# A change to a kernel

A Trainium2 kernel in raw Bass. Each change is traced through the code before it is run; then its result is given, and at the end why.

## The inputs

From the reference program:

~~~python
kernel_name = 'mk_macaron_d1_jaxref_r8_57b42b'
~~~

The reference program's inputs, by name, type and shape:

~~~text
L0_attn_x: float32 [32, 256, 128]
L0_attn_W_qk: float32 [128, 256]
L0_attn_b_qk: float32 [256]
L0_attn_W_v: float32 [128, 256]
L0_attn_b_v: float32 [256]
L0_attn_W_g: float32 [128, 256]
L0_attn_b_g: float32 [256]
L0_attn_W_o: float32 [256, 128]
L0_attn_b_o: float32 [128]
L0_ffn_Wfc_s: float32 [128, 512]
L0_ffn_bfc_s: float32 [512]
L0_ffn_Wproj_s: float32 [512, 128]
L0_ffn_bproj_s: float32 [128]
L0_ffn_Wr: float32 [128, 8]
L0_ffn_Wfc: float32 [8, 128, 512]
L0_ffn_bfc: float32 [8, 512]
L0_ffn_Wproj: float32 [8, 512, 128]
L0_ffn_bproj: float32 [8, 128]
~~~

## The kernel

This version passes the check below. Parts that the changes do not touch are left out, as marked.

~~~python
import math
from contextlib import ExitStack
import numpy as np
import concourse.bass as bass
from concourse import mybir
F32 = mybir.dt.float32
F32R = mybir.dt.float32r
U32 = mybir.dt.uint32
I32 = mybir.dt.int32
ALU = mybir.AluOpType
ACT = mybir.ActivationFunctionType
AX = mybir.AxisListType
ds = bass.ds
P = 128
SEQ = 256
TB = SEQ // P
HEADS, KD, VD = 16, 8, 16
VB = HEADS * VD
HID = 512
NE = 8
EX = NE + 1
JOB = 512
SUB = JOB // P
CH = HID // P
TOKENS = 32 * SEQ
SEQS = TOKENS // SEQ
BLOCKS = TOKENS // P
HALF = BLOCKS // 2
TILES = TOKENS // JOB
GRAIN = JOB // 2
MOST = TOKENS // 2 // GRAIN
PAIR_JOBS = NE // 2
HALF_JOBS = -(-(TOKENS // GRAIN + NE - 1) // 2)
ENTRIES = HALF_JOBS + PAIR_JOBS
JOBS = 2 * HALF_JOBS
LN_EPS = 1e-5
RMS_EPS = float(np.finfo(np.float32).eps)
DENOM_LO, DENOM_HI = 1.0, 50000.0
UP_RING, G_RING = 3, 8
PAIRS = HEADS // 2
QUADS, A_RING = HEADS // 4, 2
ROUTE, PLACE = 12, 42
HALF_TILES = TILES // 2
UP_SETS, STAGES = 3, 3
TURN_AT, SPLIT_AT, COUNT_AT, PLACE_AT = 1, 4, 15, 17
ROUTING_STEPS = {12: 4, 13: 5, 14: 5, 16: 1, 18: 12, 19: 12, 20: 12}
SHARED_FIRST = (16, 13)
CAUSAL = 3 * P
ROW = 2 * HID
C_ID, C_BEFORE, C_IOTA = 0, P, 2 * P
C_LOWER = C_IOTA + NE
C_FULL = C_LOWER + NE * NE
C_EVEN = C_FULL + MOST
C_ENTRY = C_EVEN + PAIR_JOBS
C_END = C_ENTRY + 2 * ENTRIES
def job_order():
    shared = [("shared", t) for t in range(TILES)]
    pairs, whole = ([[("routed", HALF_JOBS * half + k) for k in ks] for half in range(2)]
                    for ks in (range(PAIR_JOBS), range(PAIR_JOBS, HALF_JOBS)))
    routed_order = []
    for half in range(2):
        for i, pair in enumerate(pairs[half]):
            routed_order += [pair] + whole[half][3 * i:3 * i + 3]
        routed_order += whole[half][3 * PAIR_JOBS:]
    assert sorted(routed_order) == sorted(pairs[0] + whole[0] + pairs[1] + whole[1])
    jobs, routed_before, shared_before, sets_before = [], 0, 0, 0
    for layer in range(2):
        order = shared[:SHARED_FIRST[layer]] + routed_order + shared[SHARED_FIRST[layer]:]
        for at, (kind, k) in enumerate(order):
            routed = kind == "routed"
            pair = routed and k % HALF_JOBS < PAIR_JOBS
            sets = range(sets_before, sets_before + (2 if pair else 1 if routed else 0))
            entry = ENTRIES * (k // HALF_JOBS) + (2 * (k % HALF_JOBS) if pair else k % HALF_JOBS + PAIR_JOBS)
            jobs.append({"n": len(jobs), "layer": layer, "routed": routed, "k": k, "half": k // HALF_JOBS if routed else None,
                         "first": at == 0, "last": at == len(order) - 1, "ordinal": routed_before if routed else shared_before,
                         "pair": pair, "sets": sets, "entry": entry})
            routed_before += routed
            shared_before += not routed
            sets_before += len(sets)
    return jobs
def set_users(jobs):
    return {s: (job, i) for job in jobs for i, s in enumerate(job["sets"])}
def down_schedule(jobs):
    users, slots, last = set_users(jobs), {}, -1
    for s, (job, i) in sorted(users.items()):
        free = users[s - 2][0]["n"] + 2 if s >= 2 else 0
        at = min(max(job["n"], free, last + (i > 0)), job["n"] + 1)
        assert at >= free
        slots.setdefault(at, []).append(s)
        last = at
    return slots
def ffn_programs(nc, m):
    sb, pb, sem = m["placed"]("ffn", m["region"]), m["bank"], m["sem"]
    jobs = job_order()
    of_layer = [[job for job in jobs if job["layer"] == layer] for layer in range(2)]
    routed_jobs = [job for job in jobs if job["routed"]]
    users, down_slots = set_users(jobs), down_schedule(jobs)
    x, w_hi, w_lo, ident = m["x"], m["w_hi"], m["w_lo"], m["ident"][:]
    slot, gate, ring, wr, biases = m["slot"], m["gate"], m["ring"], m["wr"], m["biases"]
    eps, half_neg, euler, egap = m["eps"], m["half_neg"], m["euler"], m["egap"]
    xn = sb("xn", [P, BLOCKS, P])
    again = m["placed"]("ffn_again", m["region"])
    w_up = [again("w_up2", [P, 2, HID], F32R)]
    w_down = [sb("w_down0", [P, 2, HID], F32R), again("w_down1", [P, 2, HID], F32R)]
    big_odd = again("big1", [P, 4 * JOB])
    w_up = [sb(f"w_up{i}", [P, 2, HID], F32R) for i in range(2)] + w_up
    big_even = m["placed"]("ffn_big", m["region"] + 4 * (BLOCKS * P + 6 * HID))("big0", [P, 4 * JOB])
    h = [sb(f"h{i}", [P, 2 * JOB]) for i in range(4)]
    const, ones = sb("const", [P, C_END]), sb("ones", [P, P])
    before = const[:, C_BEFORE:C_BEFORE + P]
    xf = [sb(f"xf{i}", [P, JOB]) for i in range(2)]
    xj = [sb(f"xj{i}", [P, SUB, P]) for i in range(2)]
    stats = [sb(f"stats{i}", [P, SUB, 6]) for i in range(2)]
    mv = [sb(f"mv{i}", [P, SUB, 2]) for i in range(2)]
    veps, rstd = sb("veps", [P, SUB]), [sb(f"rstd{i}", [P, SUB]) for i in range(2)]
    mv1, veps1, rstd1, shifted = sb("mv1", [P, HALF, 2]), *(sb(n, [P, HALF]) for n in ("veps1", "rstd1", "shifted"))
    logits = sb("logits", [P, HALF, NE])
    gap, egap1 = sb("gap", [P, BLOCKS]), sb("egap1", [P, BLOCKS])
    best = [sb(f"best{i}", [P, HALF]) for i in range(2)]
    number, total, counts = sb("number", [P, HALF]), sb("total", [P, NE]), sb("counts", [P, NE])
    parts_of, start, end = (sb(n, [P, 2, NE]) for n in ("parts_of", "start", "end"))
    first_slot, whole_slots, shift = (sb(n, [P, NE]) for n in ("first_slot", "whole_slots", "shift"))
    pairs, above = sb("pairs", [P, 2, NE, NE]), sb("above", [P, PAIR_JOBS])
    pad, over, slot_f = sb("pad", [P, 1]), sb("over", [P, ENTRIES]), sb("slot_f", [P, BLOCKS])
    expert, table = sb("expert", [P, ENTRIES]), sb("table", [P, 2 * ENTRIES], I32)
    x_hi, x_lo = sb("x_hi", [P, JOB], F32R), sb("x_lo", [P, JOB], F32R)
    h_hi = [sb(f"h_hi{i}", [P, 2 * JOB], F32R) for i in range(2)]
    h_lo = [sb(f"h_lo{i}", [P, 2 * JOB], F32R) for i in range(2)]
    bias_up = [sb(f"bias_up{i}", [P, CH]) for i in range(UP_SETS)]
    bias_down = [sb(f"bias_down{i}", [P, 1]) for i in range(2)]
    y_sb, y_rows = xf[0], sb("y_rows", [P, SUB, P])
    staging = m["placed"]("ffn_stage", m["region"] + 4 * BLOCKS * P)
    stage = [staging(f"stage{i}", [P, ROW])[:] for i in range(STAGES)]
    up_ps = [pb(i) for i in range(UP_RING)]
    y_ps, t_ps, b_ps = pb(3), pb(4), pb(5)
    turn_ps, r_ps = pb(6), pb(7)
    logits_ps, counts_ps, total_ps = r_ps[:, 0:HALF * NE], r_ps[0:BLOCKS, HALF * NE:HALF * NE + NE], r_ps[:, HALF * NE + NE:HALF * NE + 2 * NE]
    loaded_x = [sem(f"loaded_x{i}") for i in range(3)]
    loaded_small, loaded_const = sem("loaded_small"), sem("loaded_const")
    loaded_w = [sem(f"loaded_w{i}") for i in range(STAGES)]
    w_hi_done, w_lo_done = sem("w_hi_done"), sem("w_lo_done")
    cleared, stored, preset = [sem(f"cleared{i}") for i in range(2)], sem("stored"), sem("preset")
    var_eps1, rstd1_done, shift_done = sem("var_eps1"), sem("rstd1_done"), sem("shift_done")
    stats_step, var_eps, rstd_done, xn_done = sem("stats_step"), sem("var_eps"), sem("rstd_done"), sem("xn_done")
    xn_turned, xf_done, logits_done = sem("xn_turned"), sem("xf_done"), sem("logits_done")
    route, gap_done, egap_done, gate_step = sem("route"), sem("gap_done"), sem("egap_done"), sem("gate_step")
    counted, placed, totalled = sem("counted"), sem("placed"), sem("totalled")
    table_done, slots_done = sem("table_done"), sem("slots_done")
    x_loaded = [sem(f"x_loaded{i}") for i in range(2)]
    x_turned, x_hi_done, x_lo_done = sem("x_turned"), sem("x_hi_done"), sem("x_lo_done")
    up_ready, down_ready = [sem(f"up_ready{i}") for i in range(UP_SETS)], sem("down_ready")
    up_done, gelu_done, hi_done, lo_done = sem("up_done"), sem("gelu_done"), sem("hi_done"), sem("lo_done")
    down_half, y_taken, y_turned = sem("down_half"), sem("y_taken"), sem("y_turned")
    rows_done, y_stored, x_updated = sem("rows_done"), m["y_stored"], sem("x_updated")
    scattered, gathered, combined = [sem(f"scattered{i}") for i in range(2)], m["gathered"], sem("combined")
    STATS = 2 * SUB
    counted_here = {"updates": 0, "combined": 0}
    def rows_of(dram, job):
        at = SUB * (job["k"] % HALF_JOBS)
        return dram[job["half"]][:, at:at + SUB, :]
    def up_weights_at(s):
        return 48 * (s // UP_SETS + 1)
    def norms_over(layer):
        return {"scattered": 16 * BLOCKS * (layer + 1), "turned": JOBS * layer + TILES * layer + HALF_TILES}
    def gathers(layer, half):
        first = BLOCKS * (2 * layer + half)
        return range(first, first + BLOCKS)
    def block_and_choice(k):
        return k // BLOCKS % 2 * HALF + k % BLOCKS // 2, k % 2
    def sync_const(sp):
        sp.dma_start(const[:], m["const_dram"]).then_inc(loaded_const, 16)
    def sync_load(sp):
        sp.dma_start(x[:, 0:2 * SUB, :], m["x_dram"][:, 0:2 * SUB, :]).then_inc(loaded_x[0], 16)
        sp.dma_start(ident, m["ident_dram"]).then_inc(loaded_small, 16)
        sync_const(sp)
        for dst, src in ((wr[:], m["wr_dram"]), (biases[:], m["bias_dram"])):
            sp.dma_start(dst, src).then_inc(loaded_small, 16)
        sp.dma_start(x[:, 2 * SUB:HALF, :], m["x_dram"][:, 2 * SUB:HALF, :]).then_inc(loaded_x[1], 16)
        sync_weights(sp, 0)
        sp.dma_start(x[:, HALF:, :], m["x_dram"][:, HALF:, :]).then_inc(loaded_x[2], 16)
        sync_clear(sp, 0)
        for e in range(1, STAGES):
            sync_weights(sp, e)
        sync_clear(sp, 1)
        for e in range(STAGES, EX):
            sync_weights(sp, e)
        sp.wait_ge(w_lo_done, EX)
    def sync_weights(sp, e):
        if e >= STAGES:
            sp.wait_ge(w_lo_done, e - STAGES + 1)
        up, down = m["w_dram"][e]
        sp.dma_start(stage[e % STAGES][:, 0:HID], up).then_inc(loaded_w[e % STAGES], 16)
        sp.dma_start(stage[e % STAGES][:, HID:].rearrange("p (c n) -> p c n", c=CH), down).then_inc(loaded_w[e % STAGES], 16)
    def sync_clear(sp, half):
        if half == 0:
            sp.wait_ge(preset, 2)
        for t in range(HALF_JOBS):
            sp.dma_start(m["x_slots"][half][:, SUB * t:SUB * (t + 1), :], y_rows[:]).then_inc(cleared[half], 16)
    def load_job(sp, job):
        ordinal = job["ordinal"]
        if ordinal >= 2:
            sp.wait_ge(x_turned, routed_jobs[ordinal - 2]["n"] + 1)
        sp.wait_ge(scattered[job["half"]], 16 * BLOCKS * (job["layer"] + 1))
        sp.dma_start(xj[ordinal % 2][:], rows_of(m["x_slots"], job)).then_inc(x_loaded[ordinal % 2], 16)
    def place_up(sp, job):
        sp.wait_ge(table_done, 2 * job["layer"] + job["half"] + 1)
        for at, s in enumerate(job["sets"]):
            e = sp.value_load(table[0:1, job["entry"] + at:job["entry"] + at + 1], min_val=1, max_val=NE)
            if s >= UP_SETS:
                sp.wait_ge(gelu_done, CH * (users[s - UP_SETS][0]["n"] + 1))
            if s % UP_SETS == 2:
                sp.wait_ge(scattered[0], norms_over(job["layer"])["scattered"])
                sp.wait_ge(x_turned, norms_over(job["layer"])["turned"])
            for i, part in enumerate((w_hi, w_lo)):
                sp.dma_start(w_up[s % UP_SETS][:, i, :].bitcast(F32), part[:, ds(e, 1), 0:HID].squeeze(1).bitcast(F32))\
                  .then_inc(up_ready[s % UP_SETS], 16)
            sp.dma_start(bias_up[s % UP_SETS][:], biases[:, ds(e, 1), 0:CH].squeeze(1)).then_inc(up_ready[s % UP_SETS], 16)
    def sync_jobs(sp, layer):
        for job in of_layer[layer]:
            if job["routed"]:
                load_job(sp, job)
                place_up(sp, job)
    def sync_store(sp, half):
        for t in range(half * TILES // 2, (half + 1) * TILES // 2):
            sp.wait_ge(combined, gathers(1, half)[0] + 2 * SUB * (t - half * TILES // 2 + 1))
            sp.wait_ge(x_updated, TILES + t + 1)
            sp.dma_start(m["out_dram"][:, SUB * t:SUB * (t + 1), :], x[:, SUB * t:SUB * (t + 1), :]).then_inc(stored, 16)
    def sync_end(sp):
        sp.wait_ge(stored, 16 * TILES)
        for half in range(2):
            sp.wait_ge(cleared[half], 16 * HALF_JOBS)
        sp.wait_ge(y_stored, 16 * 2 * JOBS)
    def turn_rows(pe, layer, t):
        at = TILES * layer + t
        pe.wait_ge(xn_done, SUB * (at + 1))
        in_head = t < HALF_TILES
        back = 2 if in_head else 1
        if at >= back:
            pe.wait_ge(xf_done, at - back + 1)
        if t == HALF_TILES:
            pe.wait_ge(slots_done, 2 * layer + 1)
        bank = t_ps if in_head and t % 2 == 0 else turn_ps
        for j in range(SUB):
            last = pe.transpose(bank[:, j * P:(j + 1) * P], xn[:, SUB * t + j, :], ident)
        last.then_inc(xn_turned, 1)
    def score_rows(pe, layer, t):
        pe.wait_ge(xf_done, TILES * layer + t + 1)
        if t == HALF_TILES:
            pe.wait_ge(route, PLACE * 2 * layer + ROUTE + 3)
        for j in range(SUB):
            cols = slice((SUB * (t % HALF_TILES) + j) * NE, (SUB * (t % HALF_TILES) + j + 1) * NE)
            last = pe.matmul(logits_ps[:, cols], xf[t % 2 if t < HALF_TILES else 1][:, j * P:(j + 1) * P], wr[:], start=True, stop=True)
        last.then_inc(logits_done, 1)
    def count_rows(pe, q):
        chosen = chosen_of(q)
        pe.wait_ge(loaded_const, 16 * (q // 2 + 1))
        pe.wait_ge(route, PLACE * q + ROUTE)
        for e in range(NE):
            last = pe.matmul(counts_ps[:, e:e + 1], chosen[:, e, :], ones[:, 0:1], start=True, stop=True)
        last.then_inc(counted, 1)
    def place_rows(pe, q):
        chosen, ahead = chosen_of(q), ahead_of(q)
        pe.wait_ge(route, PLACE * q + ROUTE + 2)
        pe.matmul(total_ps, ones[0:BLOCKS, :], counts[0:BLOCKS, :], start=True, stop=True).then_inc(totalled, 1)
        pe.matmul(turn_ps, before, chosen.rearrange("p e c -> p (e c)"), start=True, stop=False)
        pe.matmul(turn_ps, ones[0:BLOCKS, :], ahead.rearrange("p e c -> p (e c)"), start=False, stop=True).then_inc(placed, 1)
    def tensor_route(pe, layer):
        if layer == 0:
            pe.wait_ge(loaded_small, 48)
        for t in range(HALF_TILES):
            turn_rows(pe, layer, t)
            if t:
                score_rows(pe, layer, t - 1)
        score_rows(pe, layer, HALF_TILES - 1)
        count_rows(pe, 2 * layer)
        place_rows(pe, 2 * layer)
    def tensor_between(pe, layer, i):
        t = HALF_TILES + i - TURN_AT
        if HALF_TILES <= t - 1 < TILES:
            score_rows(pe, layer, t - 1)
        if HALF_TILES <= t < TILES:
            turn_rows(pe, layer, t)
        if i == COUNT_AT:
            count_rows(pe, 2 * layer + 1)
        if i == PLACE_AT:
            place_rows(pe, 2 * layer + 1)
    def shares(job):
        return [slice(i * GRAIN, (i + 1) * GRAIN) for i in range(2)] if job["pair"] else [slice(0, JOB)]
    def tensor_jobs(pe, layer):
        def turn(job):
            if job["routed"]:
                pe.wait_ge(x_loaded[job["ordinal"] % 2], 16 * (job["ordinal"] // 2 + 1))
            else:
                pe.wait_ge(xn_done, SUB * (TILES * layer + job["k"] + 1))
            for j in range(SUB):
                rows = xj[job["ordinal"] % 2][:, j, :] if job["routed"] else xn[:, SUB * job["k"] + j, :]
                last = pe.transpose(t_ps[:, j * P:(j + 1) * P], rows, ident)
            last.then_inc(x_turned, 1)
        def up(job):
            n = job["n"]
            pe.wait_ge(x_lo_done, n + 1)
            for s in job["sets"]:
                pe.wait_ge(up_ready[s % UP_SETS], up_weights_at(s))
            weights = [(w_up[s % UP_SETS][:, 0, :], w_up[s % UP_SETS][:, 1, :]) for s in job["sets"]]\
                or [(w_hi[:, 0, 0:HID], w_lo[:, 0, 0:HID])]
            for c in range(CH):
                q = CH * n + c
                if q >= UP_RING:
                    pe.wait_ge(gelu_done, q if c == 0 else q - UP_RING + 1)
                for cols, parts in zip(shares(job), weights):
                    bank = up_ps[c % UP_RING][:, cols]
                    hi, lo = (part[:, c * P:(c + 1) * P] for part in parts)
                    pe.matmul(bank, hi, x_hi[:, cols], start=True, stop=False)
                    pe.matmul(bank, hi, x_lo[:, cols], start=False, stop=False)
                    last = pe.matmul(bank, lo, x_hi[:, cols], start=False, stop=True)
                last.then_inc(up_done, 1)
# ... lines 317 to 335 left out
        def back(job):
            pe.wait_ge(y_taken, job["n"] + 1)
            if not job["first"]:
                earlier = jobs[job["n"] - 1]
                pe.wait_ge(rows_done if earlier["routed"] else x_updated, earlier["ordinal"] + 1)
            for j in range(SUB):
                last = pe.transpose(b_ps[:, j * P:(j + 1) * P], y_sb[:, j * P:(j + 1) * P], ident)
            last.then_inc(y_turned, 1)
# ... lines 344 to 359 left out
    def take_turned(act, layer, t):
        at = TILES * layer + t
        act.wait_ge(xn_turned, at + 1)
        in_head = t < HALF_TILES
        back = 2 if in_head else 1
        if at >= back:
            act.wait_ge(logits_done, at - back + 1)
        act.activation(xf[t % 2 if in_head else 1][:], t_ps if in_head and t % 2 == 0 else turn_ps, ACT.Copy).then_inc(xf_done, 1)
    def round_weights(act, e):
        act.wait_ge(loaded_w[e % STAGES], 32 * (e // STAGES + 1))
        act.activation(w_hi[:, e, :], stage[e % STAGES], ACT.Copy).then_inc(w_hi_done, 1)
    def scalar_route(act, layer):
        if layer == 0:
            act.wait_ge(loaded_small, 48)
        for t in range(HALF_TILES):
            take_turned(act, layer, t)
            if layer == 0 and t == 3:
                round_weights(act, 0)
    def scalar_between(act, layer, i):
        t = HALF_TILES + i
        if t < TILES:
            act.wait_ge(shift_done, layer + 1)
            for j in range(SUB):
                n = SUB * t + j
                act.activation(xn[:, n, :], x[:, n, :], ACT.Identity, bias=shifted[:, n - HALF:n - HALF + 1],
                               scale=rstd1[:, n - HALF:n - HALF + 1]).then_inc(xn_done, 1)
        t = HALF_TILES + i - TURN_AT - 1
        if HALF_TILES <= t < TILES:
            take_turned(act, layer, t)
        if layer == 0 and 1 <= i - SPLIT_AT < EX:
            round_weights(act, i - SPLIT_AT)
    def scalar_jobs(act, layer):
        def take_x(job):
            n = job["n"]
            act.wait_ge(x_turned, n + 1)
            if n:
                act.wait_ge(up_done, CH * n)
            act.activation(x_hi[:], t_ps, ACT.Copy).then_inc(x_hi_done, 1)
        def place_down(s):
# ... lines 399 to 402 left out
            if s % 2:
                act.wait_ge(scattered[0], norms_over(layer)["scattered"])
                act.wait_ge(x_turned, norms_over(layer)["turned"])
            e = act.value_load(table[0:1, job["entry"] + at:job["entry"] + at + 1], min_val=1, max_val=NE)
            if s >= 2:
# ... lines 408 to 437 left out
        def take_rows(job):
            act.wait_ge(y_turned, job["n"] + 1)
            if job["ordinal"]:
                act.wait_ge(y_stored, 16 * job["ordinal"])
            else:
                for half in range(2):
                    act.wait_ge(cleared[half], 16 * HALF_JOBS)
            act.activation(y_rows[:].rearrange("p j c -> p (j c)"), b_ps, ACT.Copy).then_inc(rows_done, 1)
            act.wait_ge(rows_done, job["ordinal"] + 1)
            act.dma_start(rows_of(m["y_slots"], job), y_rows[:]).then_inc(y_stored, 16)
# ... lines 448 to 467 left out
    def vector_preset(dve):
        dve.memset(half_neg[:], -0.5)
        dve.memset(eps[:], LN_EPS)
        dve.memset(euler[:], float(np.e))
        dve.memset(y_rows[:], 0.0).then_inc(preset, 2)
        dve.wait_ge(loaded_small, 48)
    def chosen_of(q):
        return (big_odd if q % 2 else big_even)[:, 0:JOB].rearrange("p (e c) -> p e c", e=NE)
    def ahead_of(q):
        return (big_odd if q % 2 else big_even)[0:BLOCKS, JOB:2 * JOB].rearrange("p (e c) -> p e c", e=NE)
    def row_stats(dve, layer, t):
        at, scaled = TILES * layer + t, HALF_TILES * layer + t
        if layer == 0:
            dve.wait_ge(loaded_x[0 if t < 2 else 1 if t < HALF_TILES else 2], 16)
# ... lines 482 to 489 left out
    def split_weights(dve, e):
        dve.wait_ge(w_hi_done, e + 1)
        dve.tensor_tensor(w_lo[:, e, :], stage[e % STAGES], w_hi[:, e, :].bitcast(F32), ALU.subtract).then_inc(w_lo_done, 1)
    def vector_between(dve, layer, i, routing):
        if layer == 0 and 2 <= i - SPLIT_AT < EX + 1:
            split_weights(dve, i - SPLIT_AT - 1)
        for _ in range(ROUTING_STEPS.get(i, 0)):
            next(routing, None)
    def choose_and_place(dve, q):
# ... lines 499 to 509 left out
        if half:
            dve.wait_ge(scattered[0], norms_over(layer)["scattered"])
            dve.wait_ge(x_turned, norms_over(layer)["turned"])
            dve.wait_ge(slots_done, q)
        else:
            dve.memset(ones[:], 1.0)
            dve.wait_ge(loaded_const, 16 * (layer + 1))
        dve.wait_ge(logits_done, TILES * layer + HALF_TILES * (half + 1))
        dve.tensor_copy(logits[:].rearrange("p n e -> p (n e)"), logits_ps).then_inc(route, 1)
        yield
# ... lines 520 to 638 left out
    def vector_route(dve, layer):
# ... lines 640 to 649 left out
        for step, _ in enumerate(choose_and_place(dve, 2 * layer)):
            if step == ROUTE:
                for t in range(middle, TILES):
                    row_stats(dve, layer, t)
        dve.wait_ge(rstd1_done, layer + 1)
        dve.scalar_tensor_tensor(shifted[:], mv1[:, :, 0], -1.0, rstd1[:], ALU.mult, ALU.mult).then_inc(shift_done, 1)
    def normalise(dve, layer, t):
        dve.wait_ge(rstd_done, HALF_TILES * layer + t + 1)
        for j in range(SUB):
            dve.tensor_scalar(xn[:, SUB * t + j, :], x[:, SUB * t + j, :], mv[t % 2][:, j, 0:1], rstd[t % 2][:, j:j + 1],
                              ALU.subtract, ALU.mult).then_inc(xn_done, 1)
    def vector_gates(dve, q):
        rows = slice(q % 2 * HALF, (q % 2 + 1) * HALF)
        dve.wait_ge(egap_done, q + 1)
        dve.tensor_scalar(egap1[:, rows], egap[:, rows], 2.0, 2.0, ALU.mult, ALU.add).then_inc(gate_step, 1)
        dve.wait_ge(gate_step, 3 * q + 1)
        dve.reciprocal(gate[:, 0, rows], egap1[:, rows]).then_inc(gate_step, 1)
        dve.wait_ge(gate_step, 3 * q + 2)
        dve.tensor_tensor(gate[:, 1, rows], gate[:, 0, rows], egap[:, rows], ALU.mult).then_inc(gate_step, 1)
        dve.wait_ge(gate_step, 3 * q + 3)
    def combine(dve, k):
        n, choice = block_and_choice(k)
        dve.wait_ge(gathered[k % G_RING], 16 * (k // G_RING + 1))
        dve.wait_ge(x_updated, counted_here["updates"])
        if choice:
            dve.wait_ge(combined, k)
        dve.scalar_tensor_tensor(x[:, n, :], ring[:, k % G_RING, :], gate[:, choice, n:n + 1], x[:, n, :],
                                 ALU.mult, ALU.add).then_inc(combined, 1)
        counted_here["combined"] = k + 1
    def vector_jobs(dve, layer, meanwhile):
        def split_x(job):
            n = job["n"]
            dve.wait_ge(x_hi_done, n + 1)
            dve.tensor_tensor(x_lo[:], t_ps, x_hi[:].bitcast(F32), ALU.subtract).then_inc(x_lo_done, 1)
        def split_h(job, s):
            n = job["n"]
            buf = h[2 * (n % 2) + s]
            dve.wait_ge(gelu_done, CH * n + 2 * s + 2)
            if n:
                dve.wait_ge(down_half, 2 * n - 1 + s)
            dve.tensor_copy(h_hi[s][:], buf[:]).then_inc(hi_done, 1)
            dve.wait_ge(hi_done, 2 * n + s + 1)
            dve.tensor_tensor(h_lo[s][:], buf[:], h_hi[s][:].bitcast(F32), ALU.subtract).then_inc(lo_done, 1)
        def update(job):
            t = job["k"]
            dve.wait_ge(y_turned, job["n"] + 1)
            if counted_here["combined"]:
                dve.wait_ge(combined, counted_here["combined"])
            rows = x[:, SUB * t:SUB * (t + 1), :].rearrange("p j c -> p (j c)")
            dve.scalar_tensor_tensor(rows, b_ps, 0.5, rows, ALU.mult, ALU.add).then_inc(x_updated, 1)
            counted_here["updates"] += 1
        mine, routing = of_layer[layer], choose_and_place(dve, 2 * layer + 1)
        split_x(mine[0])
        for i, job in enumerate(mine):
            if i + 1 < len(mine):
                split_x(mine[i + 1])
            if i >= 2 and not mine[i - 2]["routed"]:
                update(mine[i - 2])
            split_h(job, 0)
            split_h(job, 1)
            vector_between(dve, layer, i, routing)
            meanwhile(i)
        for job in mine[-2:]:
            if not job["routed"]:
                update(job)
    def row_scale(pool, layer, t):
        at, scaled = TILES * layer + t, HALF_TILES * layer + t
        pool.wait_ge(stats_step, STATS * (at + 1))
        if scaled:
            pool.wait_ge(rstd_done, scaled)
        pool.tensor_tensor(veps[:], mv[t % 2][:, :, 1], eps[:], ALU.add).then_inc(var_eps, 1)
        pool.wait_ge(var_eps, scaled + 1)
        if at >= 2:
            pool.wait_ge(xn_done, SUB * (at - 1))
        pool.tensor_tensor(rstd[t % 2][:], veps[:], half_neg[:], ALU.pow).then_inc(rstd_done, 1)
    def pool_route(pool, layer):
        if layer == 0:
            pool.wait_ge(preset, 1)
        for t in range(HALF_TILES):
            row_scale(pool, layer, t)
        pool.wait_ge(stats_step, STATS * TILES * (layer + 1))
        if layer:
            pool.wait_ge(xn_done, SUB * TILES * layer)
        pool.tensor_tensor(veps1[:], mv1[:, :, 1], eps[:, 0:1].to_broadcast([P, HALF]), ALU.add).then_inc(var_eps1, 1)
        pool.wait_ge(var_eps1, layer + 1)
        pool.tensor_tensor(rstd1[:], veps1[:], half_neg[:, 0:1].to_broadcast([P, HALF]), ALU.pow).then_inc(rstd1_done, 1)
    def slots_of(half, k):
        col = half * BLOCKS + (k % 2) * HALF + k // 2
        return bass.IndirectOffsetOnAxis(ap=slot[:, col:col + 1], axis=0)
    def pool_scatter(pool, q):
        layer, half = q // 2, q % 2
        pool.wait_ge(slots_done, q + 1)
        pool.wait_ge(xn_done, SUB * (TILES * layer + HALF_TILES * (half + 1)))
        if layer == 0:
            pool.wait_ge(cleared[half], 16 * HALF_JOBS)
        for k in range(BLOCKS):
            pool.indirect_dma_start(m["x_slot_rows"][half], slots_of(half, k), xn[:, half * HALF + k // 2, :], None)\
                .then_inc(scattered[half], 16)
        rows = slice(half * HALF, (half + 1) * HALF)
        pool.wait_ge(gap_done, q + 1)
        pool.tensor_tensor(egap[:, rows], euler[:, rows], gap[:, rows], ALU.pow).then_inc(egap_done, 1)
    def pool_gather(pool, k):
        layer, half = k // (2 * BLOCKS), k // BLOCKS % 2
        pool.wait_ge(y_stored, 16 * (JOBS * layer + HALF_JOBS * (half + 1)))
        if k >= G_RING:
            pool.wait_ge(combined, k - G_RING + 1)
        pool.indirect_dma_start(ring[:, k % G_RING, :], None, m["y_slot_rows"][half], slots_of(half, k % BLOCKS))\
            .then_inc(gathered[k % G_RING], 16)
    return {"sync_const": sync_const, "sync_load": sync_load, "sync_jobs": sync_jobs, "sync_store": sync_store, "sync_end": sync_end,
            "tensor_route": tensor_route, "tensor_jobs": tensor_jobs, "scalar_route": scalar_route, "scalar_jobs": scalar_jobs,
            "vector_preset": vector_preset, "vector_route": vector_route, "vector_gates": vector_gates, "combine": combine,
            "vector_jobs": vector_jobs, "pool_route": pool_route, "pool_scatter": pool_scatter, "pool_gather": pool_gather,
            "gathers": gathers}
def retention_programs(nc, m):
    sb, pb = m["placed"]("ret", m["region"]), m["bank"]
    def sem(n):
        return m["sem"]("ret_" + n)
    seqs = SEQS
    x, ident = m["x"], m["ident"][:]
    parts = sb("parts", [P, 2, 2, SEQ], F32R)
    x_hi = [sb(f"x_hi{i}", [P, SEQ], F32R) for i in range(2)]
    x_lo = [sb(f"x_lo{i}", [P, SEQ], F32R) for i in range(2)]
    v = [sb(f"v{i}", [P, TB, PAIRS, 3, VD]) for i in range(2)]
    r_turned = sb("r_turned", [P, TB * VB])
    mask = sb("mask", [P, 2 * P])
    decay = sb("decay", [P, 2, SEQ])
    wqk_hi = sb("wqk_hi", [P, 2 * P], F32R)
    wqk_lo = sb("wqk_lo", [P, 2 * P], F32R)
    wvg_hi = sb("wvg_hi", [P, 2 * VB], F32R)
    wvg_lo = sb("wvg_lo", [P, 2 * VB], F32R)
    wo = sb("wo", [P, VB // P, P])
    bvg = sb("bvg", [P, 2 * VB])
    bo = sb("bo", [P, P])
    f = sb("f", [P, 2, SEQ])
    sums = sb("sums", [P, SEQ])
    bqk = sb("bqk", [P, 2])
    pick = sb("pick", [P, 32 + QUADS - 1])
    eps = sb("eps", [P, TB])
    half_neg = sb("half_neg", [P, TB])
    power = sb("power", [P, TB * HEADS])
    w_qk, w_vg = sums, f[:].rearrange("p k t -> p (k t)")
    xn = sb("xn", [P, TB, P])
    carrier = sb("carrier", [P, 1])
    stats = sb("stats", [P, TB, 6])
    mv = sb("mv", [P, TB, 2])
    veps = sb("veps", [P, TB])
    rstd = sb("rstd", [P, TB])
    qk = [sb(f"qk{i}", [P, QUADS, 2, SEQ], F32R) for i in range(2)]
    gates = [sb(f"gates{i}", [P, TB, VB]) for i in range(2)]
    masked = [sb(f"masked{i}", [P, 4, CAUSAL]) for i in range(QUADS)]
    absed = [sb(f"absed{i}", [P, 4, CAUSAL]) for i in range(A_RING)]
    r_sb = [sb(f"r_sb{i}", [P, TB * VB]) for i in range(2)]
    square = sb("square", [P, TB * VB])
    denom = sb("denom", [P, TB * HEADS])
    ssum = sb("ssum", [P, TB * HEADS])
    gated_t = square
    s_ps = pb(0, 4).rearrange("p (r i c) -> p r i c", r=2, i=2)
    r_ps, a_ps, t_ps = pb(4), pb(5), pb(6)
    p_ps = pb(7).rearrange("p (k t) -> p k t", k=2)
    loaded = sem("loaded")
    split_hi, split_lo, preset = sem("split_hi"), sem("split_lo"), sem("preset")
    stats_step, var_eps, rstd_done, xn_done = sem("stats_step"), sem("var_eps"), sem("rstd_done"), sem("xn_done")
    bias_added = sem("bias_added")
    xn_turned, x_hi_done, x_lo_done = sem("xn_turned"), sem("x_hi_done"), sem("x_lo_done")
    qk_projected, v_projected, g_projected = sem("qk_projected"), sem("v_projected"), sem("g_projected")
    f_done, hi_done, lo_done = sem("f_done"), sem("hi_done"), sem("lo_done")
    qk_spread, qk_loaded = sem("qk_spread"), sem("qk_loaded")
    v_done, g_done = sem("v_done"), sem("g_done")
    scored, mask_done, off_done, mixed = sem("scored"), sem("mask_done"), sem("off_done"), sem("mixed")
    abs_done, summed = sem("abs_done"), sem("summed")
    sums_taken, sums_turned = sem("sums_taken"), sem("sums_turned")
    r_evicted, r_back, r_taken, square_done = sem("r_evicted"), sem("r_back"), sem("r_taken"), sem("square_done")
    norm_step, root_done, r_gated, norm_applied = sem("norm_step"), sem("root_done"), sem("r_gated"), sem("norm_applied")
    gated_turned, gated_t_done, out_done, x_updated = sem("gated_turned"), sem("gated_t_done"), sem("out_done"), sem("x_updated")
    jobs_over = 16 * JOBS
    STATS, NORM = 2 * TB, 4
    def first(b):
        return b == 0
    def after(b, n):
        return b > n
    def before_end(b, n):
        return b < seqs - n
    def sync_load(sp):
        for dst, src in ((w_qk[:], m["w_qk_dram"]), (w_vg, m["w_vg_dram"]), (bqk[:], m["b_qk_dram"]),
                         (decay[:].rearrange("p k t -> p (k t)"), m["decay_dram"]),
                         (bvg[:], m["b_vg_dram"].partition_broadcast(P)), (mask[:], m["mask_dram"]),
                         (wo[:], m["w_o_dram"]), (bo[:], m["b_o_dram"].partition_broadcast(P))):
            sp.dma_start(dst, src).then_inc(loaded, 16)
    def sync(sp):
        def spread(b, par):
            sp.wait_ge(lo_done, b + 1)
            if not first(b):
                sp.wait_ge(qk_loaded, 16 * b)
            for copy in range(4):
                src = parts[:].bitcast(F32).rearrange("p k h t -> p (k h) t")
                of_q, of_k = copy // 2, 2 + copy % 2
                sp.dma_start(m["qk_copies"][:, copy], src[:, of_q:of_k + 1:of_k - of_q, :]).then_inc(qk_spread, 16)
            sp.wait_ge(qk_spread, 64 * (b + 1))
            if after(b, 1):
                sp.wait_ge(scored, PAIRS * (b - 1))
            sp.dma_start(qk[par][:].bitcast(F32).rearrange("p g k t -> p g (k t)"), m["qk_rows"]).then_inc(qk_loaded, 16)
        for b in range(seqs):
            spread(b, b % 2)
    def tensor(pe):
        def turn(b):
            pe.wait_ge(xn_done, TB * (b + 1))
            if isinstance(b, int) and b == 1:
                pe.wait_ge(g_done, 1)
            elif not first(b):
                pe.wait_ge(g_done, b - 1)
            for j in range(TB):
                last = pe.transpose(p_ps[:, 0, j * P:(j + 1) * P], xn[:, j, :], ident)
            last.then_inc(xn_turned, 1)
        def project_qk(b, par):
            pe.wait_ge(x_lo_done, b + 1)
            for k in range(2):
                cols = slice(k * P, (k + 1) * P)
                pe.matmul(p_ps[:, k, :], wqk_hi[:, cols], x_hi[par][:], start=True, stop=False)
                pe.matmul(p_ps[:, k, :], wqk_hi[:, cols], x_lo[par][:], start=False, stop=False)
                last = pe.matmul(p_ps[:, k, :], wqk_lo[:, cols], x_hi[par][:], start=False, stop=True)
            last.then_inc(qk_projected, 1)
        def project_rows(par, cols, done):
            for j in range(TB):
                hi, lo = (part[par][:, j * P:(j + 1) * P] for part in (x_hi, x_lo))
                pe.matmul(p_ps[:, j, :], hi, wvg_hi[:, cols], start=True, stop=False)
                pe.matmul(p_ps[:, j, :], hi, wvg_lo[:, cols], start=False, stop=False)
                last = pe.matmul(p_ps[:, j, :], lo, wvg_hi[:, cols], start=False, stop=True)
            last.then_inc(done, 1)
        def project_v(b, par):
            if first(b):
                pe.wait_ge(f_done, 1)
            elif before_end(b, 1):
                pe.wait_ge(f_done, b + 2)
            else:
                pe.wait_ge(g_done, b)
            project_rows(par, slice(0, VB), v_projected)
        def project_g(b, par):
            pe.wait_ge(v_done, b + 1)
            project_rows(par, slice(VB, 2 * VB), g_projected)
        def scores(b, par, p):
            if p == 0:
                pe.wait_ge(qk_loaded, 16 * (b + 1))
            if not first(b) or p >= 2:
                pe.wait_ge(off_done, PAIRS * b + p - 1)
            for block_of_k in (1, 0):
                for i in range(2):
                    g, j = (2 * p + i) // 4, (2 * p + i) % 4
                    rows = slice(32 * j, 32 * j + 32)
                    q, k = qk[par][rows, g, 0, block_of_k * P:SEQ], qk[par][rows, g, 1, block_of_k * P:(block_of_k + 1) * P]
                    out = s_ps[:, p % 2, i, P:SEQ] if block_of_k else s_ps[:, p % 2, i, SEQ:2 * SEQ]
                    last = pe.matmul(out, k, q, start=True, stop=True)
            last.then_inc(scored, 1)
        def mix(b, par, half, i):
            if i == 0:
                pe.wait_ge(off_done, PAIRS * b + 4 * half + 4)
                if half == 0:
                    pe.wait_ge(v_done, b + 1)
                    if not first(b):
                        pe.wait_ge(r_evicted, b)
            base = half * SEQ
            for j in range(TB):
                for quarter in range(4):
                    p = 4 * half + quarter
                    rows = slice(32 * quarter, 32 * quarter + 32)
                    values = v[par][:, j, p, i:i + 2, :].rearrange("p a d -> p (a d)")
                    scores_of = masked[p // 2][:, 2 * (p % 2) + i, :]
                    src = scores_of[:, 0:P] if j else scores_of[:, P:3 * P]
                    last = pe.matmul(r_ps[rows, base + j * P:base + SEQ], values, src,
                                     start=(i == 0 and j == 0), stop=(i == 1 and j == 1))
            if i == 1:
                last.then_inc(mixed, 1)
        def add_up(b, r):
            pe.wait_ge(abs_done, QUADS * b + r + 1)
            if r == 0 and not first(b):
                pe.wait_ge(sums_taken, b)
            one = pick[:, QUADS - 1 - r:QUADS - 1 - r + 32]
            for j in range(TB):
                for quarter in range(4):
                    rows = slice(32 * quarter, 32 * quarter + 32)
                    cols = slice(0, P) if j else slice(P, CAUSAL)
                    last = pe.matmul(a_ps[rows, j * P:SEQ], one, absed[r % A_RING][:, quarter, cols],
                                     start=(r == 0 and j == 0), stop=(r == QUADS - 1 and j == 1))
            last.then_inc(summed, 1)
        def turn_r(b):
            pe.wait_ge(r_evicted, b + 1)
            if after(b, 1):
                pe.wait_ge(x_updated, b - 1)
            for j in range(TB):
                for k in range(VB // P):
                    last = pe.transpose(t_ps[:, j * VB + k * P:j * VB + (k + 1) * P],
                                        r_turned[:, k * SEQ + j * P:k * SEQ + (j + 1) * P], ident)
            last.then_inc(r_back, 1)
        def turn_sums(b):
            pe.wait_ge(sums_taken, b + 1)
            pe.wait_ge(square_done, b + 1)
            for j in range(TB):
                last = pe.transpose(t_ps[:, j * P:(j + 1) * P], sums[:, j * P:(j + 1) * P], ident)
            last.then_inc(sums_turned, 1)
        def turn_gated(b, par):
            pe.wait_ge(norm_applied, b + 1)
            if before_end(b, 1):
                pe.wait_ge(norm_step, NORM * (b + 1) + 1)
            else:
                pe.wait_ge(x_updated, b)
            for j in range(TB):
                for k in range(VB // P):
                    last = pe.transpose(t_ps[:, k * SEQ + j * P:k * SEQ + (j + 1) * P],
                                        r_sb[par][:, j * VB + k * P:j * VB + (k + 1) * P], ident)
            last.then_inc(gated_turned, 1)
        def project_out(b):
            pe.wait_ge(gated_t_done, b + 1)
            for j in range(TB):
                for k in range(VB // P):
                    last = pe.matmul(t_ps[:, j * P:(j + 1) * P], gated_t[:, k * SEQ + j * P:k * SEQ + (j + 1) * P],
                                     wo[:, k, :], start=(k == 0), stop=(k == VB // P - 1))
            last.then_inc(out_done, 1)
        def sequence(b, par):
            for p in range(PAIRS):
                if p < PAIRS - 1:
                    scores(b, par, p + 1)
                elif before_end(b, 1):
                    scores(b + 1, 1 - par, 0)
                if p == 0:
                    if not first(b):
                        add_up(b - 1, 2)
                    if after(b, 2):
                        turn_gated(b - 3, 1 - par)
                if p == 1:
                    if before_end(b, 2):
                        turn(b + 2)
                    if not first(b):
                        mix(b - 1, 1 - par, 1, 0)
                if p == 2 and not first(b):
                    mix(b - 1, 1 - par, 1, 1)
                    add_up(b - 1, 3)
                if p == 3:
                    if after(b, 2):
                        project_out(b - 3)
                    if before_end(b, 2):
                        project_qk(b + 2, par)
                if p == 4:
                    add_up(b, 0)
                    if not first(b):
                        turn_r(b - 1)
                if p == 5:
                    if before_end(b, 1):
                        project_v(b + 1, 1 - par)
                    add_up(b, 1)
                if p == 6:
# ... lines 999 to 1029 left out
    def scalar_prepare(act):
        act.wait_ge(loaded, 128)
        act.activation(wqk_hi[:], w_qk[:], ACT.Copy).then_inc(split_hi, 1)
        act.activation(wvg_hi[:], w_vg, ACT.Copy).then_inc(split_hi, 1)
    def scalar(act):
        def take_x(b, par):
            act.wait_ge(xn_turned, b + 1)
            act.activation(x_hi[par][:], p_ps[:, 0, :], ACT.Copy).then_inc(x_hi_done, 1)
        def round_qk(b):
            act.wait_ge(f_done, b + 1)
            if not first(b):
                act.wait_ge(qk_spread, 64 * b)
            act.activation(parts[:, :, 0, :], f[:], ACT.Copy).then_inc(hi_done, 1)
        def take_off(b, p):
            act.wait_ge(mask_done, PAIRS * b + p + 1)
            heads = slice(2 * (p % 2), 2 * (p % 2) + 2)
            act.activation(masked[p // 2][:, heads, 2 * P:3 * P], s_ps[:, p % 2, :, 3 * P:4 * P], ACT.Copy).then_inc(off_done, 1)
        def magnitudes(b, q):
            act.wait_ge(off_done, PAIRS * b + 2 * q + 2)
            if not first(b) or q >= A_RING:
                act.wait_ge(summed, QUADS * b + q - A_RING + 1)
            act.activation(absed[q % A_RING][:], masked[q][:], ACT.Abs).then_inc(abs_done, 1)
        def evict_r(b):
            act.wait_ge(mixed, 2 * (b + 1))
            if not first(b):
                act.wait_ge(r_back, b)
            act.activation(r_turned[:], r_ps, ACT.Copy).then_inc(r_evicted, 1)
        def take_r(b, par):
            act.wait_ge(r_back, b + 1)
            if after(b, 1):
                act.wait_ge(gated_turned, b - 1)
            act.activation(r_sb[par][:], t_ps, ACT.Copy).then_inc(r_taken, 1)
            if after(b, 1):
                act.wait_ge(out_done, b - 1)
            act.activation(square[:], t_ps, ACT.Square).then_inc(square_done, 1)
        def take_sums(b):
            act.wait_ge(summed, QUADS * (b + 1))
            if not first(b):
                act.wait_ge(sums_turned, b)
            act.activation(sums[:], a_ps[:, 0:SEQ], ACT.Copy).then_inc(sums_taken, 1)
        def take_gated(b):
            act.wait_ge(gated_turned, b + 1)
            if before_end(b, 1):
                act.wait_ge(norm_step, NORM * (b + 1) + 3)
            act.activation(gated_t[:], t_ps, ACT.Copy).then_inc(gated_t_done, 1)
# ... lines 1075 to 1135 left out
        def prep_normalise(b):
            dve.wait_ge(rstd_done, b + 1)
            dve.wait_ge(stats_step, STATS * (b + 1))
            if not first(b):
                dve.wait_ge(xn_turned, b)
            for j in range(TB):
                dve.tensor_scalar(xn[:, j, :], x[:, ds(TB * b + j, 1), :].squeeze(1), mv[:, j, 0:1],
                                  rstd[:, j:j + 1], ALU.subtract, ALU.mult).then_inc(xn_done, 1)
        def split_x(b, par):
            dve.wait_ge(x_hi_done, b + 1)
            dve.tensor_tensor(x_lo[par][:], p_ps[:, 0, :], x_hi[par][:].bitcast(F32), ALU.subtract).then_inc(x_lo_done, 1)
        def fold_decay(b):
            dve.wait_ge(qk_projected, b + 1)
            if not first(b):
                dve.wait_ge(lo_done, b)
            for k in range(2):
                last = dve.scalar_tensor_tensor(f[:, k, :], p_ps[:, k, :], bqk[:, k:k + 1], decay[:, k, :], ALU.add, ALU.mult)
            last.then_inc(f_done, 1)
        def split_qk(b):
            dve.wait_ge(hi_done, b + 1)
            dve.tensor_tensor(parts[:, :, 1, :], f[:], parts[:, :, 0, :].bitcast(F32), ALU.subtract).then_inc(lo_done, 1)
        def take_v(b, par):
            dve.wait_ge(v_projected, b + 1)
            if after(b, 1):
                dve.wait_ge(mixed, 2 * (b - 1))
            pairs = "p (q i d) -> p q i d"
            for j in range(TB):
                last = dve.tensor_tensor(v[par][:, j, :, 0:3:2, :], p_ps[:, j, :].rearrange(pairs, q=PAIRS, i=2),
                                         bvg[:, 0:VB].rearrange(pairs, q=PAIRS, i=2), ALU.add)
            last.then_inc(v_done, 1)
        def take_g(b, par):
            dve.wait_ge(g_projected, b + 1)
            if after(b, 1):
                dve.wait_ge(r_gated, b - 1)
            dve.tensor_tensor(gates[par][:], p_ps, bvg[:, VB:2 * VB].unsqueeze(1).to_broadcast([P, TB, VB]), ALU.add)\
               .then_inc(g_done, 1)
        def apply_mask(b, p):
            dve.wait_ge(scored, PAIRS * b + p + 1)
            if not first(b):
                dve.wait_ge(mixed, 2 * (b - 1) + p // 4 + 1)
                dve.wait_ge(abs_done, QUADS * (b - 1) + p // 2 + 1)
            heads = slice(2 * (p % 2), 2 * (p % 2) + 2)
            dve.tensor_tensor(masked[p // 2][:, heads, 0:2 * P], s_ps[:, p % 2, :, P:3 * P],
                              mask[:].unsqueeze(1).to_broadcast([P, 2, 2 * P]), ALU.mult).then_inc(mask_done, 1)
# ... lines 1180 to 1189 left out
        def norm_power(b):
            base = NORM * b
            dve.wait_ge(norm_step, base + 2)
            dve.wait_ge(square_done, b + 1)
            if not first(b):
                dve.wait_ge(norm_applied, b)
            dve.tensor_reduce(ssum[:], square[:].rearrange("p (h d) -> p h d", d=VD), AX.X, ALU.add).then_inc(norm_step, 1)
            dve.wait_ge(norm_step, base + 3)
            dve.scalar_tensor_tensor(ssum[:], ssum[:], 1.0 / VD, denom[:], ALU.mult, ALU.add).then_inc(norm_step, 1)
        def norm_apply(b, par):
            wide = r_sb[par][:].rearrange("p (h d) -> p h d", d=VD)
            dve.wait_ge(r_gated, b + 1)
            dve.wait_ge(root_done, b + 1)
            dve.tensor_tensor(wide, wide, ssum[:].unsqueeze(2).to_broadcast([P, TB * HEADS, VD]), ALU.mult)\
               .then_inc(norm_applied, 1)
        def update(b):
            dve.wait_ge(out_done, b + 1)
            dve.wait_ge(bias_added, b + 1)
            rows = x[:, ds(TB * b, TB), :].rearrange("p j c -> p (j c)")
            dve.tensor_tensor(rows, t_ps[:, 0:SEQ], rows, ALU.add).then_inc(x_updated, 1)
# ... lines 1210 to 1261 left out
        def prep_rstd(b):
            pool.wait_ge(stats_step, STATS * (b + 1))
            if not first(b):
                pool.wait_ge(xn_done, TB * b)
            pool.tensor_tensor(veps[:], mv[:, :, 1], eps[:], ALU.add).then_inc(var_eps, 1)
            pool.wait_ge(var_eps, b + 1)
            pool.tensor_tensor(rstd[:], veps[:], half_neg[:], ALU.pow).then_inc(rstd_done, 1)
        def add_bias(b):
            pool.wait_ge(xn_done, TB * (b + 1))
            rows = x[:, ds(TB * b, TB), :]
            pool.tensor_tensor(rows, rows, bo[:].unsqueeze(1).to_broadcast([P, TB, P]), ALU.add).then_inc(bias_added, 1)
        def apply_gates(b, par):
            pool.wait_ge(r_taken, b + 1)
            pool.wait_ge(g_done, b + 1)
            flat = r_sb[par][:].rearrange("p (j c) -> p j c", j=TB)
            pool.tensor_tensor(flat, flat, gates[par][:], ALU.mult).then_inc(r_gated, 1)
        def root(b):
            pool.wait_ge(norm_step, NORM * (b + 1))
            pool.tensor_tensor(ssum[:], ssum[:], power[:], ALU.pow).then_inc(root_done, 1)
# ... lines 1281 to 1307 left out
def build(nc, x, const, mask, decay, w_qk, b_qk, w_vg, b_vg, w_o, b_o, wfc_s, wproj_s, wr, wfc, wproj, biases,
          x_slots, y_slots, qk_copies, out):
    ctx = ExitStack()
    with ctx:
        def sb(n, shape, dt=F32):
            return ctx.enter_context(nc.sbuf_tensor(n, shape, dt))
        def sem(n):
            return ctx.enter_context(nc.semaphore(n))
        psum = ctx.enter_context(nc.psum_tensor("psum", [P, 8, 512], F32))
        def bank(k, count=1):
            return psum[:, k:k + count, :].rearrange("p k c -> p (k c)")
        def placed(prefix, start):
            at = [start]
            def allocate(n, shape, dt=F32):
                t = nc.alloc_sbuf_tensor_at(f"{prefix}_{n}", shape, dt, offset=at[0])
                at[0] += -(-4 * math.prod(shape[1:]) // 32) * 32
                assert at[0] <= nc.sbuf_top, (prefix, n, at[0], nc.sbuf_top)
                return t
            return allocate
# ... lines 1327 to 1349 left out
        def spread(ks, i, start, each):
            return ks[max(0, (i - start) * each):max(0, (i - start + 1) * each)]
# ... lines 1352 to 1364 left out
        def _(pe):
            ffn["tensor_route"](pe, 0)
            ffn["tensor_jobs"](pe, 0)
            ret["tensor"](pe)
            ffn["tensor_route"](pe, 1)
            ffn["tensor_jobs"](pe, 1)
        @block.scalar
        def _(act):
            ffn["scalar_route"](act, 0)
            ffn["scalar_jobs"](act, 0)
            ret["scalar_prepare"](act)
            ret["scalar"](act)
            ffn["scalar_route"](act, 1)
            ffn["scalar_jobs"](act, 1)
        @block.vector
        def _(dve):
            def in_jobs(layer):
                first_gather = TILES + HALF_JOBS + 4
                last_gather = TILES + JOBS + 3
                def meanwhile(i):
                    i += TILES - SHARED_FIRST[layer]
                    if i == first_gather:
                        ffn["vector_gates"](dve, 2 * layer)
# ... lines 1388 to 1395 left out
            def in_retention(b, p):
                for k in spread(gathers(0, 1), 2 * b + p - 1, 0, 2) if p in (1, 2) else ():
                    ffn["combine"](dve, k)
# ... lines 1399 to 1410 left out
            def in_retention(b, place):
                for k in gathers(0, 1)[4 * (b + 1) + place:4 * (b + 1) + (4 if place == 2 else place + 1)]:
                    ffn["pool_gather"](pool, k)
# ... lines 1414 to 1427 left out
def causal_mask():
    tri = np.triu(np.ones((P, P)))
    return np.concatenate([tri, tri], axis=1).astype(np.float32)
def decay_factors():
    gamma = (1.0 - 2.0 ** (-5.0 - np.arange(HEADS)))[:, None]
    at = np.arange(SEQ)[None, :]
    scale = np.sqrt((1.0 - gamma ** (at + 1)) / (1.0 - gamma))
    both = np.stack([gamma ** (at - P) / scale, gamma ** (P - at)], axis=1)
    return np.repeat(both, KD, axis=0).reshape(P, 2 * SEQ).astype(np.float32)
# ... lines 1437 to 1450 left out
def kernel(L0_attn_x, L0_attn_W_qk, L0_attn_b_qk, L0_attn_W_v, L0_attn_b_v, L0_attn_W_g, L0_attn_b_g,
# ... lines 1452 to 1478 left out
    for name, a in arrays.items():
        a = np.ascontiguousarray(a)
        feeds[f"in_{name}"] = a
        args.append(nc.dram_tensor(f"in_{name}", a.shape, mybir.dt.from_np(a.dtype), kind="ExternalInput").ap())
    for name in ("x_slots", "y_slots"):
        args.append([nc.dram_tensor(f"{name}{half}", (HALF_JOBS * JOB, P), F32).ap() for half in range(2)])
    args.append(nc.dram_tensor("qk_copies", (4 * P, 2 * SEQ), F32).ap())
    args.append(nc.dram_tensor("out", feeds["in_x"].shape, F32, kind="ExternalOutput").ap())
# ... lines 1487 to 1490 left out
~~~

## The check

Each version is built for the chip and then run in the instruction-level simulator with its race detector on. The run must end, and the outputs must be finite and agree with the reference within bounds. A version can fail by a data race, a semaphore race, a deadlock, NaN or inf, wrong values, a read of memory that it has not written, or a refusal by the build. The simulator fills memory that was never written with NaN and refuses most reads of bytes that still belong to an earlier tile.

## Change 1, to the kernel above

~~~diff
--- before.py
+++ after.py
@@ -42,9 +42,9 @@
 ROUTE, PLACE = 12, 42
 HALF_TILES = TILES // 2
 UP_SETS, STAGES = 3, 3
-TURN_AT, SPLIT_AT, COUNT_AT, PLACE_AT = 1, 4, 15, 17
+TURN_AT, SPLIT_AT, COUNT_AT, PLACE_AT = 1, 1, 15, 17
 ROUTING_STEPS = {12: 4, 13: 5, 14: 5, 16: 1, 18: 12, 19: 12, 20: 12}
-SHARED_FIRST = (16, 13)
+SHARED_FIRST = (13, 13)
 CAUSAL = 3 * P
 ROW = 2 * HID
 C_ID, C_BEFORE, C_IOTA = 0, P, 2 * P
@@ -148,6 +148,7 @@
     table_done, slots_done = sem("table_done"), sem("slots_done")
     x_loaded = [sem(f"x_loaded{i}") for i in range(2)]
     x_turned, x_hi_done, x_lo_done = sem("x_turned"), sem("x_hi_done"), sem("x_lo_done")
+    m["x_turned"] = x_turned
     up_ready, down_ready = [sem(f"up_ready{i}") for i in range(UP_SETS)], sem("down_ready")
     up_done, gelu_done, hi_done, lo_done = sem("up_done"), sem("gelu_done"), sem("hi_done"), sem("lo_done")
     down_half, y_taken, y_turned = sem("down_half"), sem("y_taken"), sem("y_turned")
@@ -830,6 +831,7 @@
     def before_end(b, n):
         return b < seqs - n
     def sync_load(sp):
+        sp.wait_ge(m["x_turned"], TILES + JOBS)
         for dst, src in ((w_qk[:], m["w_qk_dram"]), (w_vg, m["w_vg_dram"]), (bqk[:], m["b_qk_dram"]),
                          (decay[:].rearrange("p k t -> p (k t)"), m["decay_dram"]),
                          (bvg[:], m["b_vg_dram"].partition_broadcast(P)), (mask[:], m["mask_dram"]),
~~~

### Trace

1. The hunks, in order.
   - `SPLIT_AT` goes 4→1: this moves `round_weights` (Scalar) and `split_weights` (Vector) in layer 0. `stage`, `w_hi`, `w_lo`, `loaded_w` and `w_lo_done` are touched.
   - `SHARED_FIRST` goes (16,13)→(13,13): this moves layer 0's job numbers, and through `in_jobs` its gather slots.
   - `m["x_turned"]` publishes a semaphore.
   - The retention `sync_load` gains `wait_ge(m["x_turned"], TILES + JOBS)`.

2. Constants: TOKENS 8192, TILES 16, BLOCKS 64, HALF 32, HALF_JOBS 20, JOBS 40, ENTRIES 24. Layer 0 formerly ran shared n=0..15, then routed 16..55. It now runs shared 0..12, routed 13..52, shared 13..15 as n=53..55. Layer 1 still starts at 56, with its first routed job at 69.

3. Weight timing. `1 <= i - SPLIT_AT < EX` rounds e=1..8 at i=2..9. `2 <= i - SPLIT_AT < EX + 1` splits e=1..8 at i=3..10. Formerly the splits ended at i=13 with routed work at 16; now they end at 10 with routed work at 13, the same distance of three. For e=3, Sync waits `w_lo_done` 1 (expert 0, split outside this loop in unprinted lines). For e=4 it waits for 2, given by the split at i=3, and Scalar rounds e=4 at i=5. For e=8 it waits for 6 (split e=5, i=7), rounded at i=9. Each wait looks back two iterations, so no cycle appears.

4. Does `stage` still get read when expert weights land? The stages cover region bytes 32768..45056, exactly `w_down0`, `w_up0`, `w_up1`. Sync ends its load with `wait_ge(w_lo_done, EX)` before any `place_up`, which protects both `w_up` buffers. For `w_down0`, `place_down` is partly left out; its first slot is n=13, three iterations past the last split, as before.

5. Could `w_up2`, `w_down1` or `big1` overwrite xn needed by late shared jobs? They occupy 4096+4096+8192 = 16384 bytes, which is blocks 0..31, tiles 0..7. The guard is `x_turned` ≥ 8 for layer 0, and those tiles are turned at n=0..7. Tiles 13..15 lie at 26624..32768, outside the overlap.

6. Second-half routing runs on Vector at i=12..20 with `count_rows` at 15 and `place_rows` at 17. Its `logits_done` 16 comes from tiles 8..15, turned at i=1..8 and scored at 2..9. Half-1 jobs begin at n=33, well after. First-half tables come from `vector_route`, before any job.

7. Bank 5 hand-over. Job 13 (routed) waits `x_updated` 13, given when Vector runs `update(mine[12])` at i=14. Job 53 waits `rows_done` 40. Job 54 waits `x_updated` 14, from `update(mine[53])` at i=55, and job 55 waits 15 from the tail loop. At i=55 Vector also needs `gelu_done` of job 55, which does not need `back(54)` on the printed lines; the Tensor job loop is left out.

8. Gathers: `i += TILES - SHARED_FIRST[layer]` now adds 3 in layer 0, so `first_gather` 40 falls at real i=37. Half 0 ends at n=32, the old margin. The body after `vector_gates` is left out. An update and a combine on the same x rows remain ordered by `counted_here` waits on `combined` and `x_updated`.

9. Retention overlap. Offsets: mask 16384, decay 17408, wo 25600, bvg 26624, bo 28672, f 29184, sums 31232, bqk 32256..32288. These land on xn tiles 8..15, now including tiles 13..15 read at n=53..55. Would the loads overwrite them? `x_turned` rises once per job after its last transpose; 56 = 16+40 means job 55 has read xn. Scatter reads of that half are covered by `load_job`'s wait on `scattered[1]`. The value is reachable within layer 0. The call order in `build` is left out.

10. Other writers there: Scalar's `wqk_hi` at 19456 waits `loaded` 128, hence 56 turns. `pick`, `eps`, `half_neg` and `power` at 32288..32640 also lie on tile 15. Their writers are left out. If on Vector, `update(job 55)` waits `y_turned` 56 and precedes them; if on GpSimd, the printed lines show no ordering.

11. PSUM bank 5 becomes `a_ps`. The first `add_up` waits `abs_done`, which follows `off_done`, then `mask_done`, from a Vector instruction behind the last update. The Trainium skill (the PSUM page) calls the Vector queue strict FIFO, and the chain goes through completion increments.

12. Weighing: no printed line fails. The riskiest new access is the transpose of xn tiles 13..15 against the retention loads, closed by the wait for 56. The residual risk is a race from unprinted preparation or gather lines. A pass is the forecast.

Verdict before the run: it passes the check (chance of passing: 80 in 100).

### Result

The version passed the check. It also gave the right result on a Trainium2 chip.

## Why change 1 passed

A near version failed with a data race:

~~~text
RaceCondition: Single-core race (core 0)
READ(ffn_xn_49) without proper synchronization with prior op WRITE(ret_bvg_129) that updates ret_loaded to 80, but this READ only waited on ret_loaded >= 0. The prior op is SDMA packets on HWDGE queue of SP (qSPDynamicHW) engines 0,1,2,3,4,5,6,7,8,9,10,11,12,13,14,15 (#251 on engine 0).
Prior Instruction I-1722 :  SP DMACopy out=[dt.float32@ret_bvg_129_set:[[512, 128], [1, 512]]] in=[dt.float32@in_b_vg_set:[[0, 128], [1, 512]]] queue=qSPDynamicHW mode=Copy oob_is_err=True cce_op=AluOpType.bypass single_packet=False ant_dge_precooked=True  update:S[ret_loaded]+=16
[cut]
~~~

From that version to this one:

~~~diff
--- before.py
+++ after.py
@@ -149,4 +149,5 @@
     x_loaded = [sem(f"x_loaded{i}") for i in range(2)]
     x_turned, x_hi_done, x_lo_done = sem("x_turned"), sem("x_hi_done"), sem("x_lo_done")
+    m["x_turned"] = x_turned
     up_ready, down_ready = [sem(f"up_ready{i}") for i in range(UP_SETS)], sem("down_ready")
     up_done, gelu_done, hi_done, lo_done = sem("up_done"), sem("gelu_done"), sem("hi_done"), sem("lo_done")
@@ -831,4 +832,5 @@
         return b < seqs - n
     def sync_load(sp):
+        sp.wait_ge(m["x_turned"], TILES + JOBS)
         for dst, src in ((w_qk[:], m["w_qk_dram"]), (w_vg, m["w_vg_dram"]), (bqk[:], m["b_qk_dram"]),
                          (decay[:].rearrange("p k t -> p (k t)"), m["decay_dram"]),
~~~

The easiest break is in memory shared by two phases. `SHARED_FIRST = (13, 13)` moves layer 0's shared jobs 13..15 behind the routed ones, to n=53..55. They still transpose `xn` tiles 13..15, which span region bytes 26624 to 32768. Retention reuses those bytes: `bvg` is 26624 to 28672, exactly tile 13, and `bo`, `f`, `sums` and `bqk` follow.

Without the new wait, the highest printed `x_turned` wait on Sync in layer 0 is in `load_job` for the last routed job (n=52); the one in `place_up` asks only for 8. It asks only for `routed_jobs[37]["n"] + 1` = 51. With shared jobs 0..15 first, that value already covered every shared read; now it does not.

The near version lacks `m["x_turned"] = x_turned` and `sp.wait_ge(m["x_turned"], TILES + JOBS)`. Its message names the write of `ret_bvg_129`, the fifth load (`ret_loaded` 80), against a read of `ffn_xn_49`. The printed part does not name the reader; it is likely job 53's transpose.

The wait value is 16 + 40 = 56. Each job adds one on its last transpose, and the skill's TensorE page says matmuls complete in program order, so 56 means job 55 has read `xn`. The message says only that the read was not ordered against a write that had already been made; that the read must come first, and that the bytes overlap, comes from the code.

The trace in hindsight. The forecast was right, and for the real cause. Step 9 decided it: it placed the retention loads on tiles 8..15 and closed them with the wait for 56. Its offsets, and the counts in steps 3, 5, 6, 7 and 8, recount correctly. Steps 3, 4, 7, 8, 9 and 10 touch left-out lines and say so or hedge; the open writers of `pick`, `eps`, `half_neg` and `power` in step 10 were the largest doubt. The pass shows that the race detector found no fault in those writers, the gather slots or the Tensor job loop in this run. The right result on the chip agrees, but does not by itself prove every ordering.

To carry over. When jobs that read a buffer are moved later in a phase, find the next phase's loads placed on the same bytes, and check that the loading queue waits for a completion count that includes the moved readers.
